# Pairing samples in the interaction matmuls and re-planning the PSUM banks of the dot products and the MLP

A Trainium2 kernel in raw Bass, reviewed for correctness before it was run.

## The reference

~~~python
import numpy as np
import jax
import jax.numpy as jnp
def _softmax(x, axis=-1):
    return jax.nn.softmax(x, axis=axis)
def _gelu(x):
    return jax.nn.gelu(x, approximate=True)
def _silu(x):
    return jax.nn.silu(x)
def _sigmoid(x):
    return jax.nn.sigmoid(x)
def _layernorm(x, axis=-1, eps=1e-05):
    m = jnp.mean(x, axis=axis, keepdims=True)
    v = jnp.var(x, axis=axis, keepdims=True)
    return (x - m) / jnp.sqrt(v + eps)
def _scatter_add(tgt, idx, src, axis=0):
    return tgt.at[idx].add(src)
def _segment_sum(src, seg, n):
    return jax.ops.segment_sum(src, seg, n)
kernel_name = 'mk_dlrm_tower_d1_rec_r8_dc2d2c'
def setup_inputs(seed: int=0):
    np.random.seed(seed)
    _w = jnp.asarray
    def _rec_inputs():
        import jax
        import jax.numpy as jnp
        _tk = jax.random.key(seed)
        ids = jnp.stack([jax.random.randint(jax.random.fold_in(_tk, 200 + f), (512,), 0, v, jnp.int32) for f, v in enumerate([1250, 125000, 1250, 1250, 1000, 1250, 1250, 1000, 1000, 1250, 1250, 1000, 1000, 12500, 1250, 1000, 1250, 1250, 1250, 12500, 1000, 1000, 1000, 12500, 1250, 1000])], axis=1)
        tbl_0 = 0.05 * jax.random.normal(jax.random.fold_in(_tk, 500 + 0), (1250, 128), jnp.float32)
        tbl_1 = 0.05 * jax.random.normal(jax.random.fold_in(_tk, 500 + 1), (125000, 128), jnp.float32)
        tbl_2 = 0.05 * jax.random.normal(jax.random.fold_in(_tk, 500 + 2), (1250, 128), jnp.float32)
        tbl_3 = 0.05 * jax.random.normal(jax.random.fold_in(_tk, 500 + 3), (1250, 128), jnp.float32)
        tbl_4 = 0.05 * jax.random.normal(jax.random.fold_in(_tk, 500 + 4), (1000, 128), jnp.float32)
        tbl_5 = 0.05 * jax.random.normal(jax.random.fold_in(_tk, 500 + 5), (1250, 128), jnp.float32)
        tbl_6 = 0.05 * jax.random.normal(jax.random.fold_in(_tk, 500 + 6), (1250, 128), jnp.float32)
        tbl_7 = 0.05 * jax.random.normal(jax.random.fold_in(_tk, 500 + 7), (1000, 128), jnp.float32)
        tbl_8 = 0.05 * jax.random.normal(jax.random.fold_in(_tk, 500 + 8), (1000, 128), jnp.float32)
        tbl_9 = 0.05 * jax.random.normal(jax.random.fold_in(_tk, 500 + 9), (1250, 128), jnp.float32)
        tbl_10 = 0.05 * jax.random.normal(jax.random.fold_in(_tk, 500 + 10), (1250, 128), jnp.float32)
        tbl_11 = 0.05 * jax.random.normal(jax.random.fold_in(_tk, 500 + 11), (1000, 128), jnp.float32)
        tbl_12 = 0.05 * jax.random.normal(jax.random.fold_in(_tk, 500 + 12), (1000, 128), jnp.float32)
        tbl_13 = 0.05 * jax.random.normal(jax.random.fold_in(_tk, 500 + 13), (12500, 128), jnp.float32)
        tbl_14 = 0.05 * jax.random.normal(jax.random.fold_in(_tk, 500 + 14), (1250, 128), jnp.float32)
        tbl_15 = 0.05 * jax.random.normal(jax.random.fold_in(_tk, 500 + 15), (1000, 128), jnp.float32)
        tbl_16 = 0.05 * jax.random.normal(jax.random.fold_in(_tk, 500 + 16), (1250, 128), jnp.float32)
        tbl_17 = 0.05 * jax.random.normal(jax.random.fold_in(_tk, 500 + 17), (1250, 128), jnp.float32)
        tbl_18 = 0.05 * jax.random.normal(jax.random.fold_in(_tk, 500 + 18), (1250, 128), jnp.float32)
        tbl_19 = 0.05 * jax.random.normal(jax.random.fold_in(_tk, 500 + 19), (12500, 128), jnp.float32)
        tbl_20 = 0.05 * jax.random.normal(jax.random.fold_in(_tk, 500 + 20), (1000, 128), jnp.float32)
        tbl_21 = 0.05 * jax.random.normal(jax.random.fold_in(_tk, 500 + 21), (1000, 128), jnp.float32)
        tbl_22 = 0.05 * jax.random.normal(jax.random.fold_in(_tk, 500 + 22), (1000, 128), jnp.float32)
        tbl_23 = 0.05 * jax.random.normal(jax.random.fold_in(_tk, 500 + 23), (12500, 128), jnp.float32)
        tbl_24 = 0.05 * jax.random.normal(jax.random.fold_in(_tk, 500 + 24), (1250, 128), jnp.float32)
        tbl_25 = 0.05 * jax.random.normal(jax.random.fold_in(_tk, 500 + 25), (1000, 128), jnp.float32)
        _rk = jax.random.fold_in(_tk, 7)
        r_dense = -0.000520686 + 1.00062 * jax.random.normal(jax.random.fold_in(_rk, 101), (512, 128), jnp.float32)
        W_top1 = 0.0456912 * jax.random.normal(jax.random.fold_in(_tk, 801), (479, 512), jnp.float32)
        W_top2 = 0.0441942 * jax.random.normal(jax.random.fold_in(_tk, 802), (512, 256), jnp.float32)
        W_top3 = 0.0625 * jax.random.normal(jax.random.fold_in(_tk, 803), (256, 1), jnp.float32)
        b_top1 = jnp.zeros((512,), jnp.float32)
        b_top2 = jnp.zeros((256,), jnp.float32)
        return (r_dense, ids, tbl_0, tbl_1, tbl_2, tbl_3, tbl_4, tbl_5, tbl_6, tbl_7, tbl_8, tbl_9, tbl_10, tbl_11, tbl_12, tbl_13, tbl_14, tbl_15, tbl_16, tbl_17, tbl_18, tbl_19, tbl_20, tbl_21, tbl_22, tbl_23, tbl_24, tbl_25, W_top1, b_top1, W_top2, b_top2, W_top3)
    r_dense, ids, tbl_0, tbl_1, tbl_2, tbl_3, tbl_4, tbl_5, tbl_6, tbl_7, tbl_8, tbl_9, tbl_10, tbl_11, tbl_12, tbl_13, tbl_14, tbl_15, tbl_16, tbl_17, tbl_18, tbl_19, tbl_20, tbl_21, tbl_22, tbl_23, tbl_24, tbl_25, W_top1, b_top1, W_top2, b_top2, W_top3 = _rec_inputs()
    def _L0_rec_setup():
        import jax, jax.numpy as jnp
        import numpy as np
        B, NUM_EMBS, D = (2048, 26, 128)
        key = jax.random.key(seed)
        k1, k2 = jax.random.split(key)
        dense = jax.random.normal(k1, (B, D), dtype=jnp.float32)
        embs = jax.random.normal(k2, (B, NUM_EMBS, D), dtype=jnp.float32)
        return {'dense': dense, 'embs': embs}
    _L0_rec_all = _L0_rec_setup()
    _L0_rec_in = {k: v for k, v in _L0_rec_all.items() if k in ()}
    del _L0_rec_all
    return {'r_dense': r_dense, 'ids': ids, 'tbl_0': tbl_0, 'tbl_1': tbl_1, 'tbl_2': tbl_2, 'tbl_3': tbl_3, 'tbl_4': tbl_4, 'tbl_5': tbl_5, 'tbl_6': tbl_6, 'tbl_7': tbl_7, 'tbl_8': tbl_8, 'tbl_9': tbl_9, 'tbl_10': tbl_10, 'tbl_11': tbl_11, 'tbl_12': tbl_12, 'tbl_13': tbl_13, 'tbl_14': tbl_14, 'tbl_15': tbl_15, 'tbl_16': tbl_16, 'tbl_17': tbl_17, 'tbl_18': tbl_18, 'tbl_19': tbl_19, 'tbl_20': tbl_20, 'tbl_21': tbl_21, 'tbl_22': tbl_22, 'tbl_23': tbl_23, 'tbl_24': tbl_24, 'tbl_25': tbl_25, 'W_top1': W_top1, 'b_top1': b_top1, 'W_top2': W_top2, 'b_top2': b_top2, 'W_top3': W_top3}
def reference(r_dense, ids, tbl_0, tbl_1, tbl_2, tbl_3, tbl_4, tbl_5, tbl_6, tbl_7, tbl_8, tbl_9, tbl_10, tbl_11, tbl_12, tbl_13, tbl_14, tbl_15, tbl_16, tbl_17, tbl_18, tbl_19, tbl_20, tbl_21, tbl_22, tbl_23, tbl_24, tbl_25, W_top1, b_top1, W_top2, b_top2, W_top3):
    import jax
    import jax.numpy as jnp
    def _L0_rec_ref(dense, embs):
        import jax, jax.numpy as jnp
        import numpy as np
        B, NUM_EMBS, D = (2048, 26, 128)
        T = jnp.concatenate([dense[:, None, :], embs], axis=1)
        N = T.shape[1]
        Z = jnp.einsum('bnd,bmd->bnm', T, T)
        iu0, iu1 = jnp.triu_indices(N, k=1)
        return Z[:, iu0, iu1]
    e = jnp.stack([tbl_0[ids[:, 0]], tbl_1[ids[:, 1]], tbl_2[ids[:, 2]], tbl_3[ids[:, 3]], tbl_4[ids[:, 4]], tbl_5[ids[:, 5]], tbl_6[ids[:, 6]], tbl_7[ids[:, 7]], tbl_8[ids[:, 8]], tbl_9[ids[:, 9]], tbl_10[ids[:, 10]], tbl_11[ids[:, 11]], tbl_12[ids[:, 12]], tbl_13[ids[:, 13]], tbl_14[ids[:, 14]], tbl_15[ids[:, 15]], tbl_16[ids[:, 16]], tbl_17[ids[:, 17]], tbl_18[ids[:, 18]], tbl_19[ids[:, 19]], tbl_20[ids[:, 20]], tbl_21[ids[:, 21]], tbl_22[ids[:, 22]], tbl_23[ids[:, 23]], tbl_24[ids[:, 24]], tbl_25[ids[:, 25]]], axis=1)
    z = _L0_rec_ref(r_dense, e)
    z = z.reshape(z.shape[0], -1)
    h = jnp.concatenate([z, r_dense], axis=1)
    h = jnp.maximum(h @ W_top1 + b_top1, 0.0)
    h = jnp.maximum(h @ W_top2 + b_top2, 0.0)
    y = h @ W_top3
    return y
_drawn_inputs = setup_inputs
def setup_inputs(seed=0):
    import zlib
    import numpy as np
    out = dict(_drawn_inputs(seed))
    spreads = {'b_top1': (0.0, 0.1), 'b_top2': (0.0, 0.1)}
    factors = {}
    for name, (base, spread) in spreads.items():
        noise = np.random.default_rng([zlib.crc32(name.encode()), seed]).standard_normal(out[name].shape)
        drawn = base * np.exp(spread * noise) if base else spread * noise
        out[name] = jnp.asarray(drawn.astype(out[name].dtype))
    for name, factor in factors.items():
        out[name] = (out[name] * factor).astype(out[name].dtype)
    return out
~~~

## The kernel before

This version passed the check below.

~~~python
from contextlib import ExitStack
import concourse.bass as bass
from concourse import mybir
VOCABS = [1250, 125000, 1250, 1250, 1000, 1250, 1250, 1000, 1000, 1250, 1250, 1000, 1000, 12500, 1250, 1000,
          1250, 1250, 1250, 12500, 1000, 1000, 1000, 12500, 1250, 1000]
P = 128
B = 512
F = len(VOCABS)
V = F + 1
HOT = [4, 7, 8, 11, 12, 15, 20, 21, 22, 25]
GATHERED = [f for f in range(F) if f not in HOT]
NH, NG = len(HOT), len(GATHERED)
KH = 8
KD = 6
RING = 3
LOWS = 2
HALF = 64
HALVES = B // HALF
CHUNKS = NG // 2
TURN_AT = {2: (0, 0), 4: (0, 1), 6: (1, 0), 8: (1, 1)}
PART = 4
PARTS = CHUNKS // PART
TILE = 128
TILES = B // TILE
PER_TILE = TILE // HALF
GROUPS = HALF // 4
QUAD = 32
LOW = 3
SLOTS = (V - LOW) // 4
DENSE = NH
COPIES = 2
EARLY = HALVES // 2
H1, H2 = 512, 256
N1, N2 = H1 // P, H2 // P
BANK = 512
def program(nc, table, ids_and_base, dense_t, hot_table, hot_ids, w1_pairs, w1_dense, b1, w2, b2,
            w3, y):
    f32, f32r, i32, u32 = mybir.dt.float32, mybir.dt.float32r, mybir.dt.int32, mybir.dt.uint32
    ALU = mybir.AluOpType
    ACT = mybir.ActivationFunctionType
    with ExitStack() as ctx:
        def sb(name, shape, dt=f32):
            return ctx.enter_context(nc.sbuf_tensor(name, shape, dt))
        def ps(name, shape):
            return ctx.enter_context(nc.psum_tensor(name, shape, f32))
        def sem(name):
            return ctx.enter_context(nc.semaphore(name))
        ids_sb = sb("ids_sb", [P, HALVES + 1, CHUNKS], i32)
        rows = sb("rows", [P, HALVES, CHUNKS], i32)
        gathered = sb("gathered", [P, HALVES, CHUNKS, P])
        ident = sb("ident", [P, P])
        hot_ids_sb = sb("hot_ids_sb", [NH, B], i32)
        hot_ids_r = sb("hot_ids_r", [P, B], f32r)
        wide_ids = sb("wide_ids", [P, 2, B], i32)
        warm = sb("warm", [1, 1])
        pick = sb("pick", [P, NH], f32r)
        rows_i = sb("rows_i", [P, KH], i32)
        hot_rows_sb = sb("hot_rows_sb", [P, KH])
        hot_sb = sb("hot_sb", [P, RING, KH, P])
        hot_high = sb("hot_high", [P, RING, KH, P], f32r)
        hot_low = sb("hot_low", [P, LOWS, KH, P], f32r)
        onehot = sb("onehot", [P, 2, KH, B], f32r)
        distance = sb("distance", [P, KH - KD, B])
        dense_sb = sb("dense_sb", [P, B])
        vecs = sb("vecs", [P, HALVES, HALF // 4, 4, QUAD])
        pairs = sb("pairs", [P, 2, SLOTS, TILE])
        w1p_sb = sb("w1p_sb", [P, SLOTS, H1])
        w1d_sb = sb("w1d_sb", [P, H1])
        b1_sb = sb("b1_sb", [P, N1])
        w2_sb = sb("w2_sb", [P, N1, H2])
        b2_sb = sb("b2_sb", [P, N2])
        w3_sb = sb("w3_sb", [P, N2])
        h1_sb = sb("h1_sb", [P, N1, TILE])
        h2_sb = sb("h2_sb", [P, N2, TILE])
        y_sb = distance[0:1, 0, :]
        dots = ps("dots", [P, 2, BANK])
        turned = ps("turned", [P, 2, BANK])
        mlp_ps = ps("mlp_ps", [P, 4, BANK])
        def ids_ps(f):
            return mlp_ps[:, 2 + f % 2, :]
        def found(f):
            return mlp_ps[:, f % 2, :].rearrange("p (h j g) -> p h j g", h=HALVES, j=4)
        def products_of(h):
            return dots[:, h % 2, 0:GROUPS * V].rearrange("p (g v) -> p g v", v=V)
        h1_ps = [mlp_ps[:, i, 0:TILE] for i in range(N1)]
        h2_ps = [mlp_ps[:, o, TILE:2 * TILE] for o in range(N2)]
        y_ps = mlp_ps[0:1, 2, TILE:2 * TILE]
        ids_in = sem("ids_in")
        hot_ids_in = sem("hot_ids_in")
        wide_in = [sem(f"wide_in{f}") for f in range(NH)]
        warm_zero = sem("warm_zero")
        hot_ids_zero = sem("hot_ids_zero")
        rows_counted = sem("rows_counted")
        hot_rows_ready = sem("hot_rows_ready")
        hot_in = [sem(f"hot_in{f}") for f in range(NH)]
        dense_in = sem("dense_in")
        w1_in = sem("w1_in")
        w2_in = sem("w2_in")
        small_in = sem("small_in")
        ident_zero = sem("ident_zero")
        ident_ready = sem("ident_ready")
        pairs_zero = sem("pairs_zero")
        pad_zero = sem("pad_zero")
        rows_ready = sem("rows_ready")
        landed = [sem(f"landed{n}") for n in range(HALVES * PARTS)]
        pick_ready = sem("pick_ready")
        ids_spread = sem("ids_spread")
        high_ready = sem("high_ready")
        low_ready = sem("low_ready")
        onehot_dve = sem("onehot_dve")
        distance_ready = sem("distance_ready")
        onehot_act = sem("onehot_act")
        found_ready = sem("found_ready")
        found_out = sem("found_out")
        columns_ready = sem("columns_ready")
        turned_ready = sem("turned_ready")
        vecs_dve = sem("vecs_dve")
        vecs_act = sem("vecs_act")
        dots_ready = sem("dots_ready")
        first_dve = sem("first_dve")
        first_act = sem("first_act")
        pairs_dve = sem("pairs_dve")
        pairs_act = sem("pairs_act")
        h1_sum = sem("h1_sum")
        h1_dve = sem("h1_dve")
        h1_act = sem("h1_act")
        h2_sum = sem("h2_sum")
        h2_dve = sem("h2_dve")
        h2_act = sem("h2_act")
        y_sum = sem("y_sum")
        y_out = sem("y_out")
        stored = sem("stored")
        def evacuate(copy, n):
            half, k = divmod(n, PARTS)
            src = turned[:, n % 2, 0:PART * P].rearrange("p (f j g) -> p j g f", j=4, g=HALF // 4)
            at = DENSE + 1 + k * 2 * PART
            return copy(vecs[:, half, :, :, at:at + 2 * PART].rearrange("p g j f -> p j g f"), src)
        def column(col):
            return vecs[:, :, :, :, col].rearrange("p h g j -> p h j g")
        def samples(h, j):
            at = (h * HALF + j * GROUPS) % TILE
            return slice(at, at + GROUPS)
        def spread(engine, copy, h, quads, first, done):
            tile = h // PER_TILE
            for q in range(4):
                for j in quads:
                    cols = products_of(h)[QUAD * j:QUAD * j + V + COPIES, :, LOW + q:V:4]
                    dst = pairs[QUAD * q:QUAD * q + V + COPIES, tile % 2, :, samples(h, j)]
                    last = copy(dst, cols.rearrange("p g t -> p t g"))
                if q == 0:
                    last.then_inc(first, 1)
            engine.wait_ge(first, h + 1)
            for j in quads:
                cols = products_of(h)[QUAD * j:QUAD * j + 2, :, 1:3]
                last = copy(pairs[0:2, tile % 2, 0:2, samples(h, j)], cols.rearrange("p g t -> p t g"))
            last.then_inc(done, 1)
        block = ctx.enter_context(nc.Block())
        @block.sync
        def _(sp):
            sp.dma_start(ids_sb[:, :, :], ids_and_base).then_inc(ids_in, 16)
            def widen(f):
                if f >= 2:
                    sp.wait_ge(distance_ready, (KH - KD) * (f - 1))
                sp.dma_start(wide_ids[:, f % 2, :], hot_ids[f:f + 1, :].to_broadcast([P, B])
                             ).then_inc(wide_in[f], 16)
            for f in range(NH):
                if f >= RING:
                    sp.wait_ge(low_ready, f - RING + 1)
                sp.dma_start(hot_sb[:, f % RING, :, :], hot_table[:, f, :, :]).then_inc(hot_in[f], 16)
                if f < 2:
                    widen(f)
                elif f >= RING:
                    widen(f - 1)
                if f == RING - 1:
                    sp.dma_start(dense_sb[:, :], dense_t).then_inc(dense_in, 16)
                    sp.dma_start(b1_sb[:, :], b1).then_inc(small_in, 16)
                    sp.dma_start(b2_sb[:, :], b2).then_inc(small_in, 16)
                    sp.dma_start(w3_sb[:, :], w3).then_inc(small_in, 16)
            widen(NH - 1)
            sp.dma_start(w1p_sb[:, :, :], w1_pairs).then_inc(w1_in, 16)
            sp.dma_start(w1d_sb[:, :], w1_dense).then_inc(w1_in, 16)
            sp.dma_start(w2_sb[:, :, :], w2).then_inc(w2_in, 16)
            sp.wait_ge(y_out, TILES)
            sp.dma_start(y, y_sb).then_inc(stored, 16)
            sp.wait_ge(stored, 16)
        @block.gpsimd
        def _(pool):
            nc.gpsimd.iota(rows_i[:, :], [[1, KH]], base=0, channel_multiplier=KH).then_inc(rows_counted, 1)
            nc.gpsimd.memset(ident[:, :], 0.0).then_inc(ident_zero, 1)
            pool.wait_ge(ident_zero, 1)
            nc.gpsimd.affine_select(out=ident[:, :], in_=ident[:, :], compare_op=ALU.not_equal, fill=1.0,
                                    base=0, pattern=[[-1, P]], channel_multiplier=1).then_inc(ident_ready, 1)
            for h in range(HALVES):
                if h < 2:
                    pool.wait_ge(rows_ready, h + 1)
                for c in range(CHUNKS):
                    nc.gpsimd.indirect_dma_start(
                        gathered[:, h, c, :], None, table,
                        bass.IndirectOffsetOnAxis(rows[:, h, c:c + 1].bitcast(u32), 0),
                    ).then_inc(landed[h * PARTS + c // PART], 16)
        @block.tensor
        def _(pe):
            def spread_ids(f):
                if f >= 2:
                    pe.wait_ge(onehot_dve, 2 * (f - 1))
                nc.tensor.matmul(ids_ps(f), pick[:, f:f + 1].to_broadcast([P, P]), hot_ids_r[:, :],
                                 start=True, stop=True).then_inc(ids_spread, 1)
            def look_up(f, halves=slice(0, HALVES), parts=(hot_high, hot_low)):
                columns = slice(halves.start * HALF, halves.stop * HALF)
                if f >= 2:
                    pe.wait_ge(found_out, f - 1)
                for part in parts:
                    if part is hot_high:
                        pe.wait_ge(high_ready, f + 1)
                        slot = f % RING
                    else:
                        pe.wait_ge(low_ready, f + 1)
                        slot = f % LOWS
                    for k in range(KH):
                        if part is hot_high and k in (0, KD // 2):
                            pe.wait_ge(onehot_dve, 2 * f + (1 if k == 0 else 2))
                        if part is hot_high and k >= KD:
                            pe.wait_ge(onehot_act, (KH - KD) * f + k - KD + 1)
                        last = nc.tensor.matmul(mlp_ps[:, f % 2, columns], part[:, slot, k, :],
                                                onehot[:, f % 2, k, columns],
                                                start=k == 0 and part is hot_high,
                                                stop=k == KH - 1 and part is hot_low)
                if hot_low in parts:
                    last.then_inc(found_ready, 1)
            def transposes(half, k):
                n = half * PARTS + k
                if n >= 2:
                    pe.wait_ge((vecs_dve, vecs_act)[n % 2], n // 2)
                pe.wait_ge(landed[n], 16 * PART)
                for c in range(PART):
                    last = nc.tensor.transpose(turned[:, n % 2, c * P:(c + 1) * P],
                                               gathered[:, half, k * PART + c, :], ident[:, :])
                last.then_inc(turned_ready, 1)
            def dot_products(h):
                n = (h + 1) * PARTS
                pe.wait_ge(vecs_dve, (n + 1) // 2)
                pe.wait_ge(vecs_act, n // 2)
                pe.wait_ge(columns_ready, 1 if h < EARLY else 2)
                if h >= 2:
                    pe.wait_ge(pairs_dve, h - 1)
                    pe.wait_ge(pairs_act, h - 1)
                for g in range(GROUPS):
                    for j in range(4):
                        sample = vecs[:, h, g, j, :]
                        last = nc.tensor.matmul(products_of(h)[QUAD * j:QUAD * j + QUAD, g, :], sample,
                                                sample[:, 0:V], start=True, stop=True, tile_position=(0, QUAD * j))
                last.then_inc(dots_ready, 1)
            def dense_layer(t, i):
                if t == 0 and i == 0:
                    pe.wait_ge(found_out, NH - 1)
                if t == 0 and i == 1:
                    pe.wait_ge(columns_ready, 2)
                if t and i == 0:
                    pe.wait_ge(h2_dve, t)
                if t and i == 1:
                    pe.wait_ge(h2_act, t)
                if t and i == 2:
                    pe.wait_ge(y_out, t)
                nc.tensor.matmul(h1_ps[i], w1d_sb[:, i * P:(i + 1) * P], dense_sb[:, t * TILE:(t + 1) * TILE],
                                 start=True, stop=False)
            def first_layer(t, i):
                if t:
                    dense_layer(t, i)
                if i == 0:
                    pe.wait_ge(pairs_dve, PER_TILE * (t + 1))
                    pe.wait_ge(pairs_act, PER_TILE * (t + 1))
                for s in range(SLOTS):
                    last = nc.tensor.matmul(h1_ps[i], w1p_sb[:, s, i * P:(i + 1) * P], pairs[:, t % 2, s, :],
                                            start=False, stop=s == SLOTS - 1)
                last.then_inc(h1_sum, 1)
            def second_layer(t):
                for o in range(N2):
                    for i in range(N1):
                        if o == 0:
                            if i % 2 == 0:
                                pe.wait_ge(h1_dve, 2 * t + i // 2 + 1)
                            else:
                                pe.wait_ge(h1_act, 2 * t + i // 2 + 1)
                        last = nc.tensor.matmul(h2_ps[o], w2_sb[:, i, o * P:(o + 1) * P], h1_sb[:, i, :],
                                                start=i == 0, stop=i == N1 - 1)
                    last.then_inc(h2_sum, 1)
            def third_layer(t):
                pe.wait_ge(h2_dve, t + 1)
                nc.tensor.matmul(y_ps, w3_sb[:, 0:1], h2_sb[:, 0, :], start=True, stop=False)
                pe.wait_ge(h2_act, t + 1)
                nc.tensor.matmul(y_ps, w3_sb[:, 1:2], h2_sb[:, 1, :], start=False, stop=True).then_inc(y_sum, 1)
            def warm_up(n):
                for i in range(n):
                    nc.tensor.matmul(turned[:, 0, 0:P], ident[:, :], ident[:, :], start=True, stop=True)
            pe.wait_ge(ident_ready, 1)
            warm_up(4)
            pe.wait_ge(pick_ready, 2)
            spread_ids(0)
            spread_ids(1)
            warm_up(5)
            for f in range(NH - 1):
                look_up(f)
                if f + 2 < NH:
                    spread_ids(f + 2)
                if f in TURN_AT:
                    transposes(*TURN_AT[f])
            look_up(NH - 1, slice(0, EARLY))
            pe.wait_ge(pad_zero, 1)
            pe.wait_ge(pairs_zero, 1)
            pe.wait_ge(small_in, 48)
            pe.wait_ge(w1_in, 32)
            pe.wait_ge(w2_in, 16)
            for t in range(TILES):
                h = PER_TILE * t
                if t == 0:
                    transposes(2, 0)
                    transposes(2, 1)
                    dot_products(0)
                    transposes(3, 0)
                    late = slice(EARLY, HALVES)
                    look_up(NH - 1, late, (hot_high,))
                    dense_layer(0, 0)
                    dot_products(1)
                    look_up(NH - 1, late, (hot_low,))
                    dense_layer(0, 2)
                    dense_layer(0, 3)
                    continue
                dot_products(h)
                if t >= 2:
                    third_layer(t - 2)
                    transposes(h + 1, 0)
                    first_layer(t - 1, 0)
                    transposes(h + 1, 1)
                else:
                    transposes(h + 1, 1)
                    dense_layer(0, 1)
                    first_layer(t - 1, 0)
                first_layer(t - 1, 1)
                dot_products(h + 1)
                if t + 1 < TILES:
                    transposes(h + 2, 0)
                first_layer(t - 1, 2)
                if t + 1 < TILES:
                    transposes(h + 2, 1)
                first_layer(t - 1, 3)
                second_layer(t - 1)
            t = TILES - 1
            third_layer(t - 1)
            for i in range(N1):
                first_layer(t, i)
            second_layer(t)
            third_layer(t)
        @block.vector
        def _(dve):
            copy = nc.vector.tensor_copy
            def look_up(f):
                dve.wait_ge(ids_spread, f + 1)
                if f >= 2:
                    dve.wait_ge(found_ready, f - 1)
                n = KD // 2
                for k in (0, n):
                    nc.vector.tensor_tensor(
                        onehot[:, f % 2, k:k + n, :], ids_ps(f).unsqueeze(1).to_broadcast([P, n, B]),
                        hot_rows_sb[:, k:k + n].unsqueeze(2).to_broadcast([P, n, B]), ALU.is_equal,
                    ).then_inc(onehot_dve, 1)
                dve.wait_ge(high_ready, f + 1)
                if f >= LOWS:
                    dve.wait_ge(found_ready, f - LOWS + 1)
                nc.vector.tensor_tensor(hot_low[:, f % LOWS, :, :], hot_sb[:, f % RING, :, :],
                                        hot_high[:, f % RING, :, :].bitcast(f32),
                                        ALU.subtract).then_inc(low_ready, 1)
            def turned_out(half, k):
                n = half * PARTS + k
                if n % 2 == 0:
                    dve.wait_ge(turned_ready, n + 1)
                    evacuate(copy, n).then_inc(vecs_dve, 1)
            def products(h):
                dve.wait_ge(dots_ready, h + 1)
                spread(dve, copy, h, (0, 1), first_dve, pairs_dve)
            def first_layer(t, i):
                dve.wait_ge(h1_sum, N1 * t + i + 1)
                nc.vector.tensor_scalar(h1_sb[:, i, :], h1_ps[i], b1_sb[:, i:i + 1], 0.0,
                                        ALU.add, ALU.max).then_inc(h1_dve, 1)
            def second_layer(t):
                dve.wait_ge(h2_sum, N2 * t + 1)
                nc.vector.tensor_scalar(h2_sb[:, 0, :], h2_ps[0], b2_sb[:, 0:1], 0.0,
                                        ALU.add, ALU.max).then_inc(h2_dve, 1)
            def third_layer(t):
                dve.wait_ge(y_sum, t + 1)
                copy(y_sb[:, t * TILE:(t + 1) * TILE], y_ps).then_inc(y_out, 1)
            nc.vector.memset(warm[:, :], 0.0).then_inc(warm_zero, 1)
            nc.vector.memset(hot_ids_r[:, :].bitcast(f32), 0.0).then_inc(hot_ids_zero, 1)
            dve.wait_ge(rows_counted, 1)
            copy(hot_rows_sb[:, :], rows_i[:, :]).then_inc(hot_rows_ready, 1)
            dve.wait_ge(ident_ready, 1)
            copy(pick[:, :], ident[:, 0:NH]).then_inc(pick_ready, 1)
            dve.wait_ge(hot_ids_in, 16)
            dve.wait_ge(hot_ids_zero, 1)
            copy(hot_ids_r[0:NH, :], hot_ids_sb[:, :]).then_inc(pick_ready, 1)
            dve.wait_ge(ids_in, 16)
            base = ids_sb[:, HALVES, :].unsqueeze(1).to_broadcast([P, HALVES, CHUNKS])
            nc.vector.tensor_tensor(rows[:, 0, :], ids_sb[:, 0, :], ids_sb[:, HALVES, :],
                                    ALU.add).then_inc(rows_ready, 1)
            nc.vector.tensor_tensor(rows[:, 1:HALVES, :], ids_sb[:, 1:HALVES, :], base[:, 1:HALVES, :],
                                    ALU.add).then_inc(rows_ready, 1)
            dve.wait_ge(hot_rows_ready, 1)
            for f in range(NH):
                look_up(f)
                if f - 1 in TURN_AT:
                    turned_out(*TURN_AT[f - 1])
            nc.vector.memset(vecs[:, :, :, :, V + COPIES:QUAD], 0.0).then_inc(pad_zero, 1)
            dve.wait_ge(pairs_zero, 1)
            dve.wait_ge(small_in, 48)
            for t in range(TILES):
                h = PER_TILE * t
                if t == 0:
                    turned_out(2, 0)
                    products(0)
                    turned_out(3, 0)
                    products(1)
                    continue
                products(h)
                if t >= 2:
                    third_layer(t - 2)
                    turned_out(h + 1, 0)
                first_layer(t - 1, 0)
                products(h + 1)
                if t + 1 < TILES:
                    turned_out(h + 2, 0)
                first_layer(t - 1, 2)
                second_layer(t - 1)
            t = TILES - 1
            third_layer(t - 1)
            first_layer(t, 0)
            first_layer(t, 2)
            second_layer(t)
            third_layer(t)
        @block.scalar
        def _(act):
            def copy(dst, src):
                return nc.scalar.activation(dst, src, ACT.Copy)
            def split_table(f):
                act.wait_ge(hot_in[f], 16)
                if f >= RING:
                    act.wait_ge(found_ready, f - RING + 1)
                copy(hot_high[:, f % RING, :, :], hot_sb[:, f % RING, :, :]).then_inc(high_ready, 1)
            def one_hot(f):
                act.wait_ge(wide_in[f], 16)
                if f:
                    act.wait_ge(onehot_act, (KH - KD) * f)
                if f >= 2:
                    act.wait_ge(found_ready, f - 1)
                for k in range(KD, KH):
                    nc.scalar.activation(distance[:, k - KD, :], wide_ids[:, f % 2, :], ACT.Abs,
                                         bias=hot_rows_sb[:, k:k + 1], scale=-1.0).then_inc(distance_ready, 1)
                for k in range(KD, KH):
                    act.wait_ge(distance_ready, (KH - KD) * f + k - KD + 1)
                    nc.scalar.activation(onehot[:, f % 2, k, :], distance[:, k - KD, :], ACT.Relu,
                                         bias=1.0, scale=-1.0).then_inc(onehot_act, 1)
            def keep_found(f):
                act.wait_ge(found_ready, f + 1)
                if f < COPIES:
                    copy(column(V + f), found(f))
                copy(column(f), found(f)).then_inc(found_out, 1)
            def last_found(part):
                act.wait_ge(found_ready, NH + part)
                halves = slice(part * EARLY, part * EARLY + EARLY)
                copy(column(NH - 1)[:, halves], found(NH - 1)[:, halves]).then_inc(columns_ready, 1)
            def turned_out(half, k):
                n = half * PARTS + k
                if n % 2 == 1:
                    act.wait_ge(turned_ready, n + 1)
                    evacuate(copy, n).then_inc(vecs_act, 1)
            def products(h):
                act.wait_ge(dots_ready, h + 1)
                spread(act, copy, h, (2, 3), first_act, pairs_act)
            def first_layer(t, i):
                act.wait_ge(h1_sum, N1 * t + i + 1)
                nc.scalar.activation(h1_sb[:, i, :], h1_ps[i], ACT.Relu, bias=b1_sb[:, i:i + 1]).then_inc(h1_act, 1)
            def second_layer(t):
                act.wait_ge(h2_sum, N2 * t + 2)
                nc.scalar.activation(h2_sb[:, 1, :], h2_ps[1], ACT.Relu, bias=b2_sb[:, 1:2]).then_inc(h2_act, 1)
            act.dma_start(hot_ids_sb[:, :], hot_ids).then_inc(hot_ids_in, 16)
            act.wait_ge(warm_zero, 1)
            copy(warm[:, :], warm[:, :])
            act.wait_ge(ident_ready, 1)
            nc.scalar.activation(pairs[:, :, :, :].rearrange("p a s t -> p (a s) t"),
                                 ident[:, :].unsqueeze(1).to_broadcast([P, 2 * SLOTS, TILE]), ACT.Copy,
                                 scale=0.0).then_inc(pairs_zero, 1)
            act.wait_ge(hot_rows_ready, 1)
            for f in range(NH):
                split_table(f)
                one_hot(f)
                if f:
                    keep_found(f - 1)
                if f == 1:
                    act.wait_ge(dense_in, 16)
                    copy(column(DENSE), dense_sb[:, :].rearrange("p (h j g) -> p h j g", h=HALVES, j=4))
                if f - 1 in TURN_AT:
                    turned_out(*TURN_AT[f - 1])
            last_found(0)
            act.wait_ge(pairs_zero, 1)
            act.wait_ge(small_in, 48)
            for t in range(TILES):
                h = PER_TILE * t
                if t == 0:
                    turned_out(2, 1)
                    products(0)
                    products(1)
                    last_found(1)
                    continue
                products(h)
                turned_out(h + 1, 1)
                first_layer(t - 1, 1)
                products(h + 1)
                if t + 1 < TILES:
                    turned_out(h + 2, 1)
                first_layer(t - 1, 3)
                second_layer(t - 1)
            t = TILES - 1
            first_layer(t, 1)
            first_layer(t, 3)
            second_layer(t)
def kernel(**inputs):
    import numpy as np
    import concourse.bacc as bacc
    from concourse.bass_utils import run_bass_kernel_spmd
    x = {name: np.asarray(a) for name, a in inputs.items()}
    def chunked(a):
        return a.reshape(-1, HALF, CHUNKS, 2).transpose(3, 1, 0, 2).reshape(P, -1, CHUNKS)
    first = np.cumsum([0] + [VOCABS[f] for f in GATHERED[:-1]]).astype(np.int32)
    def padded(a):
        return np.concatenate([a, np.zeros((KH * P - len(a), P), a.dtype)]).reshape(P, KH, P)
    w1 = x["W_top1"]
    ref_number = [f + 1 for f in HOT] + [0] + [f + 1 for f in GATHERED]
    pair_row = {pair: r for r, pair in enumerate(zip(*np.triu_indices(V, k=1)))}
    w1_pairs = np.zeros((P, SLOTS, H1), w1.dtype)
    for m in range(1, V):
        for n in range(m):
            if m < LOW:
                at = (n, m - 1)
            else:
                slot, quad = divmod(m - LOW, 4)
                row = V + n if n < 2 and quad == 0 and slot < 2 else n
                at = (QUAD * quad + row, slot)
            w1_pairs[at] = w1[pair_row[tuple(sorted((ref_number[n], ref_number[m])))]]
    n_pairs = V * F // 2
    arrays = {
        "table": np.concatenate([x[f"tbl_{f}"] for f in GATHERED]),
        "ids_and_base": np.ascontiguousarray(
            np.concatenate([chunked(x["ids"][:, GATHERED]), chunked(np.tile(first, (HALF, 1)))], axis=1)),
        "dense_t": np.ascontiguousarray(x["r_dense"].T),
        "hot_table": np.ascontiguousarray(np.stack([padded(x[f"tbl_{f}"]) for f in HOT], axis=1)),
        "hot_ids": np.ascontiguousarray(x["ids"][:, HOT].T),
        "w1_pairs": w1_pairs,
        "w1_dense": np.ascontiguousarray(w1[n_pairs:]),
        "b1": np.ascontiguousarray(x["b_top1"].reshape(N1, P).T),
        "w2": np.ascontiguousarray(x["W_top2"].reshape(N1, P, H2).transpose(1, 0, 2)),
        "b2": np.ascontiguousarray(x["b_top2"].reshape(N2, P).T),
        "w3": np.ascontiguousarray(x["W_top3"].reshape(N2, P).T),
    }
    nc = bacc.Bacc("TRN2", target_bir_lowering=False, num_devices=1)
    aps = [nc.dram_tensor(name, a.shape, mybir.dt.from_np(a.dtype), kind="ExternalInput").ap()
           for name, a in arrays.items()]
    y = nc.dram_tensor("y", (1, B), mybir.dt.float32, kind="ExternalOutput").ap()
    program(nc, *aps, y)
    r = run_bass_kernel_spmd(nc, [arrays], core_ids=[0])
    return r.results[0]["y"].reshape(B, 1)
~~~

## The change

The per-sample 32-column interaction matmuls become one matmul per two samples. Each has a 64-column stationary operand and a 54-column moving operand, and only the two diagonal blocks of the output are used. The wider products need two PSUM banks per half, so `dots` grows to four banks and `mlp_ps` shrinks to two. All of `h1_ps` now sits in one bank, and `h2_ps` with `y_ps` in the other. The id broadcasts borrow the second pair of `dots` banks, and the PE waits are rewritten for the new layout.

~~~diff
--- before.py
+++ after.py
@@ -23,8 +23,9 @@
 TILE = 128
 TILES = B // TILE
 PER_TILE = TILE // HALF
 GROUPS = HALF // 4
+AT_ONE = GROUPS // 2
 QUAD = 32
 LOW = 3
 SLOTS = (V - LOW) // 4
 DENSE = NH
@@ -72,20 +73,21 @@
         w3_sb = sb("w3_sb", [P, N2])
         h1_sb = sb("h1_sb", [P, N1, TILE])
         h2_sb = sb("h2_sb", [P, N2, TILE])
         y_sb = distance[0:1, 0, :]
-        dots = ps("dots", [P, 2, BANK])
+        dots = ps("dots", [P, 4, BANK])
         turned = ps("turned", [P, 2, BANK])
-        mlp_ps = ps("mlp_ps", [P, 4, BANK])
+        mlp_ps = ps("mlp_ps", [P, 2, BANK])
         def ids_ps(f):
-            return mlp_ps[:, 2 + f % 2, :]
+            return dots[:, 2 + f % 2, :]
         def found(f):
             return mlp_ps[:, f % 2, :].rearrange("p (h j g) -> p h j g", h=HALVES, j=4)
         def products_of(h):
-            return dots[:, h % 2, 0:GROUPS * V].rearrange("p (g v) -> p g v", v=V)
-        h1_ps = [mlp_ps[:, i, 0:TILE] for i in range(N1)]
-        h2_ps = [mlp_ps[:, o, TILE:2 * TILE] for o in range(N2)]
-        y_ps = mlp_ps[0:1, 2, TILE:2 * TILE]
+            banks = dots[:, 2 * (h % 2):2 * (h % 2) + 2, 0:AT_ONE * 2 * V]
+            return banks.rearrange("p b (g v) -> p b g v", v=2 * V)
+        h1_ps = [mlp_ps[:, 0, i * TILE:(i + 1) * TILE] for i in range(N1)]
+        h2_ps = [mlp_ps[:, 1, o * TILE:(o + 1) * TILE] for o in range(N2)]
+        y_ps = mlp_ps[0:1, 1, N2 * TILE:(N2 + 1) * TILE]
         ids_in = sem("ids_in")
         hot_ids_in = sem("hot_ids_in")
         wide_in = [sem(f"wide_in{f}") for f in range(NH)]
         warm_zero = sem("warm_zero")
@@ -141,19 +143,21 @@
             at = (h * HALF + j * GROUPS) % TILE
             return slice(at, at + GROUPS)
         def spread(engine, copy, h, quads, first, done):
             tile = h // PER_TILE
+            def move(q, j, kept, columns, slots):
+                columns = slice(columns.start + j % 2 * V, columns.stop + j % 2 * V, columns.step)
+                cols = products_of(h)[QUAD * j:QUAD * j + kept, :, :, columns].rearrange("p b g t -> p t b g")
+                dst = pairs[QUAD * q:QUAD * q + kept, tile % 2, slots, samples(h, j)]
+                return copy(dst.rearrange("p t (b g) -> p t b g", b=2), cols)
             for q in range(4):
                 for j in quads:
-                    cols = products_of(h)[QUAD * j:QUAD * j + V + COPIES, :, LOW + q:V:4]
-                    dst = pairs[QUAD * q:QUAD * q + V + COPIES, tile % 2, :, samples(h, j)]
-                    last = copy(dst, cols.rearrange("p g t -> p t g"))
+                    last = move(q, j, V + COPIES, slice(LOW + q, V, 4), slice(0, SLOTS))
                 if q == 0:
                     last.then_inc(first, 1)
             engine.wait_ge(first, h + 1)
             for j in quads:
-                cols = products_of(h)[QUAD * j:QUAD * j + 2, :, 1:3]
-                last = copy(pairs[0:2, tile % 2, 0:2, samples(h, j)], cols.rearrange("p g t -> p t g"))
+                last = move(0, j, 2, slice(1, 3, 1), slice(0, 2))
             last.then_inc(done, 1)
         block = ctx.enter_context(nc.Block())
         @block.sync
         def _(sp):
@@ -244,28 +248,26 @@
                 if h >= 2:
                     pe.wait_ge(pairs_dve, h - 1)
                     pe.wait_ge(pairs_act, h - 1)
                 for g in range(GROUPS):
-                    for j in range(4):
-                        sample = vecs[:, h, g, j, :]
-                        last = nc.tensor.matmul(products_of(h)[QUAD * j:QUAD * j + QUAD, g, :], sample,
-                                                sample[:, 0:V], start=True, stop=True, tile_position=(0, QUAD * j))
+                    for j in range(0, 4, 2):
+                        two = vecs[:, h, g, j:j + 2, :]
+                        last = nc.tensor.matmul(
+                            products_of(h)[QUAD * j:QUAD * j + 2 * QUAD, g // AT_ONE, g % AT_ONE, :],
+                            two.rearrange("p j f -> p (j f)"), two[:, :, 0:V], start=True, stop=True,
+                            tile_position=(0, QUAD * j))
                 last.then_inc(dots_ready, 1)
             def dense_layer(t, i):
                 if t == 0 and i == 0:
                     pe.wait_ge(found_out, NH - 1)
-                if t == 0 and i == 1:
-                    pe.wait_ge(columns_ready, 2)
-                if t and i == 0:
-                    pe.wait_ge(h2_dve, t)
-                if t and i == 1:
-                    pe.wait_ge(h2_act, t)
-                if t and i == 2:
-                    pe.wait_ge(y_out, t)
+                if t and i % 2 == 0:
+                    pe.wait_ge(h1_dve, 2 * (t - 1) + i // 2 + 1)
+                if t and i % 2 == 1:
+                    pe.wait_ge(h1_act, 2 * (t - 1) + i // 2 + 1)
                 nc.tensor.matmul(h1_ps[i], w1d_sb[:, i * P:(i + 1) * P], dense_sb[:, t * TILE:(t + 1) * TILE],
                                  start=True, stop=False)
             def first_layer(t, i):
-                if t:
+                if t or i:
                     dense_layer(t, i)
                 if i == 0:
                     pe.wait_ge(pairs_dve, PER_TILE * (t + 1))
                     pe.wait_ge(pairs_act, PER_TILE * (t + 1))
@@ -273,8 +275,13 @@
                     last = nc.tensor.matmul(h1_ps[i], w1p_sb[:, s, i * P:(i + 1) * P], pairs[:, t % 2, s, :],
                                             start=False, stop=s == SLOTS - 1)
                 last.then_inc(h1_sum, 1)
             def second_layer(t):
+                if t == 0:
+                    pe.wait_ge(columns_ready, 2)
+                else:
+                    pe.wait_ge(h2_dve, t)
+                    pe.wait_ge(h2_act, t)
                 for o in range(N2):
                     for i in range(N1):
                         if o == 0:
                             if i % 2 == 0:
@@ -285,8 +292,10 @@
                                                 start=i == 0, stop=i == N1 - 1)
                     last.then_inc(h2_sum, 1)
             def third_layer(t):
                 pe.wait_ge(h2_dve, t + 1)
+                if t:
+                    pe.wait_ge(y_out, t)
                 nc.tensor.matmul(y_ps, w3_sb[:, 0:1], h2_sb[:, 0, :], start=True, stop=False)
                 pe.wait_ge(h2_act, t + 1)
                 nc.tensor.matmul(y_ps, w3_sb[:, 1:2], h2_sb[:, 1, :], start=False, stop=True).then_inc(y_sum, 1)
             def warm_up(n):
@@ -321,10 +330,8 @@
                     look_up(NH - 1, late, (hot_high,))
                     dense_layer(0, 0)
                     dot_products(1)
                     look_up(NH - 1, late, (hot_low,))
-                    dense_layer(0, 2)
-                    dense_layer(0, 3)
                     continue
                 dot_products(h)
                 if t >= 2:
                     third_layer(t - 2)
@@ -332,9 +339,8 @@
                     first_layer(t - 1, 0)
                     transposes(h + 1, 1)
                 else:
                     transposes(h + 1, 1)
-                    dense_layer(0, 1)
                     first_layer(t - 1, 0)
                 first_layer(t - 1, 1)
                 dot_products(h + 1)
                 if t + 1 < TILES:
~~~

## The check

The check is the build for the chip, then a run in the instruction-level simulator with its race detector on. The run must end, and the outputs must be finite and agree with the reference within bounds. The ways it can end:

A. it passes
B. a data race: two accesses to the same memory (SBUF, PSUM or DRAM) that nothing orders, a PSUM bank conflict among them
C. a semaphore race: a wait that different increments can meet, or an increment or clear that is not ordered with a wait and can change what the wait sees
D. deadlock or hang: instructions wait on each other for ever, whether the build finds the cycle, the simulator stops, or the run times out
E. NaN or inf turns up in an output or on the way
F. wrong values: finite, but they differ from the reference by more than the check allows
G. a read of memory that was never written or still holds another tile's data, or an access out of bounds
H. the build refuses the kernel: no space, an operand or instruction that the hardware rules do not allow, or a check of the builder such as low-precision accumulation
I. the chip stops the program with an error

## The review, before the run

**Space and shapes.** PSUM holds 4 + 2 + 2 = 8 banks. One bank of products holds `AT_ONE * 2 * V` = 8·54 = 432 of 512 columns, so no matmul crosses a bank. The stationary view `p j f -> p (j f)` merges cleanly because the strides are 32 and 1. The moving view has 2·27 = 54 columns against an output of 54. The output starts at partition 0 or 64 with 64 columns, which matches `tile_position=(0, QUAD * j)`. A 3-D moving operand against a 2-D output is a small build risk.

**Indices.** Sample j lands on partitions 32j and up, at columns `j % 2 * V` and up, and `move` adds the same offset. `slice(30 + q, 54, 4)` yields 6 = `SLOTS` columns for every q. Group g goes to `g // AT_ONE, g % AT_ONE`, and `(b g)` with b=2 undoes it. Three free dimensions are already used by `evacuate`. The layout is correct.

**`dots` banks.** Even h uses banks 0–1 and odd h uses banks 2–3. Reuse waits for `pairs_dve` and `pairs_act` at h-1, which means half h-2 is drained. DVE reads quadrants 0–1 and ACT reads quadrants 2–3, so they share banks but no quadrant. `ids_ps(8)` and `ids_ps(9)` share banks 2–3 with half 1. PE has already passed `onehot_dve` ≥ 20 inside `look_up(NH - 1, ...)`, so this is safe.

**Accumulation bits.** `dense_layer(0, 0)` opens bank 0, and no other `start=True` reaches that bank before `first_layer(0, 0)` ends. Every later h1 group opens and closes without interleaving. The late `look_up` group keeps bank 1 to itself. Sums are not lost.

**Counts.** For t ≥ 1, `dense_layer(t, i)` waits for `h1_dve` or `h1_act` at 2(t-1)+i//2+1, exactly when tile t-1 of the same region has been read. `second_layer(t)` waits for `h2_dve` and `h2_act` ≥ t, and `third_layer(t)` for `y_out` ≥ t. Each is produced by an earlier DVE or ACT step, so no cycle was found. `columns_ready` ≥ 2 protects bank 1 from the last found columns.

**`mlp_ps` banks, the least trusted place.** Previously `h1_ps[i]` had bank i. Waits such as `pe.wait_ge(h2_dve, t)` in `dense_layer` guarded disjoint columns of a shared bank, so the old plan was ordered by bank. Now `h1_ps = [mlp_ps[:, 0, i * TILE:(i + 1) * TILE] ...]` puts all four in bank 0, on all 128 partitions.

Trace tile 0. PE finishes `first_layer(0, 0)` and raises `h1_sum` to 1. DVE may then read `h1_ps[0]`, columns 0–127 of bank 0. PE goes straight to `first_layer(0, 1)`. It calls `dense_layer(0, 1)`, which has no wait at all for t = 0 and i = 1, and writes columns 128–255 of the same bank with `start=True`. PE does not wait for `h1_dve` until `second_layer(0)`. The read and the write share a bank and quadrants, and nothing orders them.

For t ≥ 1 the waits name the previous tile's same i, never the current tile's i-1, so the hole remains. DVE reading `h1_ps[0]` and ACT reading `h1_ps[1]` are also unordered in bank 0.

Bank 1 repeats the pattern. DVE reads `h2_ps[0]` after `h2_sum` reaches 2t+1 while PE writes `h2_ps[1]`. `third_layer` first writes `y_ps` before its wait for `h2_act`, while ACT may still read `h2_ps[1]`.

The Trainium skill's "PSUM — Partial Sum Buffer" page says two engines on one bank and quadrant at once collide even at disjoint columns, reads against reads included. By bytes the new plan is fully ordered; by bank it is not. The outcome turns on the race detector treating a bank as the unit, which the old version's guards fit.

**Numerics.** The same fp32 products are formed, and the off-diagonal blocks are never copied out.

A 0.21, B 0.67, C 0.01, D 0.02, E 0.01, F 0.02, G 0.01, H 0.04, I 0.01.

Forecast: B.

## The result

The version failed with a data race.

~~~text
PsumBankConflict: PSUM bank conflict (core 0): DVE READ(mlp_ps) and the earlier PE WRITE(mlp_ps) both use PSUM bank 6, partitions 0-31, and nothing orders them: the earlier instruction is PE instruction #337 and engine DVE is only synchronized with PE instructions through #330. Two engines may not access one 2048-byte PSUM bank within the same 32-partition quadrant at the same time, reads included and whether or not their bytes overlap (here partitions 0-127 on PE and 0-127 on DVE): the bank is one single-ported RAM per partition and the hardware does not arbitrate. On trn2 the NEFF runs to completion and NRT reports TRAINIUM_NC_ERROR_TYPE_PSUM_COLLISION (NRT_EXEC_COMPLETED_WITH_ERR, code 1004), a colliding read can return corrupted data and a colliding Activation or DVE write is mostly dropped; measured for every pairing of a PE write, an Activation read or write and a DVE read or write in one block, clean across quadrants and across banks. Order the two with a semaphore wait, or put them on different banks. (neuron-cc's scheduler fences such pairs, in a pass concourse does not run; Tile serializes the accesses to each PSUM bank.)
Prior Instruction I-757 :  PE Matmult out=[dt.float32@mlp_ps_set+128:[[1024, 128], [1, 128]]] in=[dt.float32@pairs_set+640:[[1536, 128], [1, 128]], dt.float32@w1p_sb_set+2688:[[3072, 128], [1, 128]]] start_tensor_calc=False stop_tensor_calc=True tile_size=(128, 128) tile_position=(0, 0)  update:S[h1_sum]++1
Current Instruction I-1310 : DVE TensorScalarPtr wait:S[h1_sum]>=1 out=[dt.float32@h1_sb_set:[[512, 128], [1, 128]]] in=[dt.float32@mlp_ps_set:[[1024, 128], [1, 128]], dt.float32@b1_sb_set:[[4, 128], [1, 1]], 0] op0=AluOpType.add reverse0=False op1=AluOpType.max reverse1=False apply_transpose=False is_tensor_scalar_addr=False is_scalar_tensor_tensor=False is_tensor_tensor_scan=False negate_second_output=False  update:S[h1_dve]++1
~~~

## The repair

A later version passed the same check. Against the failing version:

~~~diff
--- before.py
+++ after.py
@@ -24,7 +24,6 @@
 TILES = B // TILE
 PER_TILE = TILE // HALF
 GROUPS = HALF // 4
-AT_ONE = GROUPS // 2
 QUAD = 32
 LOW = 3
 SLOTS = (V - LOW) // 4
@@ -63,7 +62,7 @@
         onehot = sb("onehot", [P, 2, KH, B], f32r)
         distance = sb("distance", [P, KH - KD, B])
         dense_sb = sb("dense_sb", [P, B])
-        vecs = sb("vecs", [P, HALVES, HALF // 4, 4, QUAD])
+        vecs = sb("vecs", [P, HALVES, QUAD, HALF])
         pairs = sb("pairs", [P, 2, SLOTS, TILE])
         w1p_sb = sb("w1p_sb", [P, SLOTS, H1])
         w1d_sb = sb("w1d_sb", [P, H1])
@@ -74,19 +73,18 @@
         h1_sb = sb("h1_sb", [P, N1, TILE])
         h2_sb = sb("h2_sb", [P, N2, TILE])
         y_sb = distance[0:1, 0, :]
-        dots = ps("dots", [P, 4, BANK])
+        dots = ps("dots", [P, 2, BANK])
         turned = ps("turned", [P, 2, BANK])
-        mlp_ps = ps("mlp_ps", [P, 2, BANK])
+        mlp_ps = ps("mlp_ps", [P, 4, BANK])
         def ids_ps(f):
-            return dots[:, 2 + f % 2, :]
+            return mlp_ps[:, 2 + f % 2, :]
         def found(f):
-            return mlp_ps[:, f % 2, :].rearrange("p (h j g) -> p h j g", h=HALVES, j=4)
+            return mlp_ps[:, f % 2, :].rearrange("p (h s) -> p h s", h=HALVES)
         def products_of(h):
-            banks = dots[:, 2 * (h % 2):2 * (h % 2) + 2, 0:AT_ONE * 2 * V]
-            return banks.rearrange("p b (g v) -> p b g v", v=2 * V)
-        h1_ps = [mlp_ps[:, 0, i * TILE:(i + 1) * TILE] for i in range(N1)]
-        h2_ps = [mlp_ps[:, 1, o * TILE:(o + 1) * TILE] for o in range(N2)]
-        y_ps = mlp_ps[0:1, 1, N2 * TILE:(N2 + 1) * TILE]
+            return dots[:, h % 2, 0:GROUPS * V].rearrange("p (g v) -> p g v", v=V)
+        h1_ps = [mlp_ps[:, i, 0:TILE] for i in range(N1)]
+        h2_ps = [mlp_ps[:, o, TILE:2 * TILE] for o in range(N2)]
+        y_ps = mlp_ps[0:1, 2, TILE:2 * TILE]
         ids_in = sem("ids_in")
         hot_ids_in = sem("hot_ids_in")
         wide_in = [sem(f"wide_in{f}") for f in range(NH)]
@@ -132,31 +130,33 @@
         y_sum = sem("y_sum")
         y_out = sem("y_out")
         stored = sem("stored")
+        BEHIND = len(TURN_AT)
+        def out_by_dve(n):
+            return max(0, (n - BEHIND + 1) // 2)
+        def out_by_act(n):
+            return n if n <= BEHIND else BEHIND + (n - BEHIND) // 2
         def evacuate(copy, n):
             half, k = divmod(n, PARTS)
-            src = turned[:, n % 2, 0:PART * P].rearrange("p (f j g) -> p j g f", j=4, g=HALF // 4)
             at = DENSE + 1 + k * 2 * PART
-            return copy(vecs[:, half, :, :, at:at + 2 * PART].rearrange("p g j f -> p j g f"), src)
+            return copy(vecs[:, half, at:at + 2 * PART, :].rearrange("p f s -> p (f s)"), turned[:, n % 2, 0:PART * P])
         def column(col):
-            return vecs[:, :, :, :, col].rearrange("p h g j -> p h j g")
+            return vecs[:, :, col, :]
         def samples(h, j):
             at = (h * HALF + j * GROUPS) % TILE
             return slice(at, at + GROUPS)
         def spread(engine, copy, h, quads, first, done):
             tile = h // PER_TILE
-            def move(q, j, kept, columns, slots):
-                columns = slice(columns.start + j % 2 * V, columns.stop + j % 2 * V, columns.step)
-                cols = products_of(h)[QUAD * j:QUAD * j + kept, :, :, columns].rearrange("p b g t -> p t b g")
-                dst = pairs[QUAD * q:QUAD * q + kept, tile % 2, slots, samples(h, j)]
-                return copy(dst.rearrange("p t (b g) -> p t b g", b=2), cols)
             for q in range(4):
                 for j in quads:
-                    last = move(q, j, V + COPIES, slice(LOW + q, V, 4), slice(0, SLOTS))
+                    cols = products_of(h)[QUAD * j:QUAD * j + V + COPIES, :, LOW + q:V:4]
+                    dst = pairs[QUAD * q:QUAD * q + V + COPIES, tile % 2, :, samples(h, j)]
+                    last = copy(dst, cols.rearrange("p g t -> p t g"))
                 if q == 0:
                     last.then_inc(first, 1)
             engine.wait_ge(first, h + 1)
             for j in quads:
-                last = move(0, j, 2, slice(1, 3, 1), slice(0, 2))
+                cols = products_of(h)[QUAD * j:QUAD * j + 2, :, 1:3]
+                last = copy(pairs[0:2, tile % 2, 0:2, samples(h, j)], cols.rearrange("p g t -> p t g"))
             last.then_inc(done, 1)
         block = ctx.enter_context(nc.Block())
         @block.sync
@@ -234,7 +234,9 @@
             def transposes(half, k):
                 n = half * PARTS + k
                 if n >= 2:
-                    pe.wait_ge((vecs_dve, vecs_act)[n % 2], n // 2)
+                    if out_by_dve(n - 1):
+                        pe.wait_ge(vecs_dve, out_by_dve(n - 1))
+                    pe.wait_ge(vecs_act, out_by_act(n - 1))
                 pe.wait_ge(landed[n], 16 * PART)
                 for c in range(PART):
                     last = nc.tensor.transpose(turned[:, n % 2, c * P:(c + 1) * P],
@@ -242,31 +244,34 @@
                 last.then_inc(turned_ready, 1)
             def dot_products(h):
                 n = (h + 1) * PARTS
-                pe.wait_ge(vecs_dve, (n + 1) // 2)
-                pe.wait_ge(vecs_act, n // 2)
+                if out_by_dve(n):
+                    pe.wait_ge(vecs_dve, out_by_dve(n))
+                pe.wait_ge(vecs_act, out_by_act(n))
                 pe.wait_ge(columns_ready, 1 if h < EARLY else 2)
                 if h >= 2:
                     pe.wait_ge(pairs_dve, h - 1)
                     pe.wait_ge(pairs_act, h - 1)
                 for g in range(GROUPS):
-                    for j in range(0, 4, 2):
-                        two = vecs[:, h, g, j:j + 2, :]
-                        last = nc.tensor.matmul(
-                            products_of(h)[QUAD * j:QUAD * j + 2 * QUAD, g // AT_ONE, g % AT_ONE, :],
-                            two.rearrange("p j f -> p (j f)"), two[:, :, 0:V], start=True, stop=True,
-                            tile_position=(0, QUAD * j))
+                    for j in range(4):
+                        sample = vecs[:, h, :, j * GROUPS + g]
+                        last = nc.tensor.matmul(products_of(h)[QUAD * j:QUAD * j + QUAD, g, :], sample,
+                                                sample[:, 0:V], start=True, stop=True, tile_position=(0, QUAD * j))
                 last.then_inc(dots_ready, 1)
             def dense_layer(t, i):
                 if t == 0 and i == 0:
                     pe.wait_ge(found_out, NH - 1)
-                if t and i % 2 == 0:
-                    pe.wait_ge(h1_dve, 2 * (t - 1) + i // 2 + 1)
-                if t and i % 2 == 1:
-                    pe.wait_ge(h1_act, 2 * (t - 1) + i // 2 + 1)
+                if t == 0 and i == 1:
+                    pe.wait_ge(columns_ready, 2)
+                if t and i == 0:
+                    pe.wait_ge(h2_dve, t)
+                if t and i == 1:
+                    pe.wait_ge(h2_act, t)
+                if t and i == 2:
+                    pe.wait_ge(y_out, t)
                 nc.tensor.matmul(h1_ps[i], w1d_sb[:, i * P:(i + 1) * P], dense_sb[:, t * TILE:(t + 1) * TILE],
                                  start=True, stop=False)
             def first_layer(t, i):
-                if t or i:
+                if t:
                     dense_layer(t, i)
                 if i == 0:
                     pe.wait_ge(pairs_dve, PER_TILE * (t + 1))
@@ -276,11 +281,6 @@
                                             start=False, stop=s == SLOTS - 1)
                 last.then_inc(h1_sum, 1)
             def second_layer(t):
-                if t == 0:
-                    pe.wait_ge(columns_ready, 2)
-                else:
-                    pe.wait_ge(h2_dve, t)
-                    pe.wait_ge(h2_act, t)
                 for o in range(N2):
                     for i in range(N1):
                         if o == 0:
@@ -293,8 +293,6 @@
                     last.then_inc(h2_sum, 1)
             def third_layer(t):
                 pe.wait_ge(h2_dve, t + 1)
-                if t:
-                    pe.wait_ge(y_out, t)
                 nc.tensor.matmul(y_ps, w3_sb[:, 0:1], h2_sb[:, 0, :], start=True, stop=False)
                 pe.wait_ge(h2_act, t + 1)
                 nc.tensor.matmul(y_ps, w3_sb[:, 1:2], h2_sb[:, 1, :], start=False, stop=True).then_inc(y_sum, 1)
@@ -331,6 +329,8 @@
                     dense_layer(0, 0)
                     dot_products(1)
                     look_up(NH - 1, late, (hot_low,))
+                    dense_layer(0, 2)
+                    dense_layer(0, 3)
                     continue
                 dot_products(h)
                 if t >= 2:
@@ -340,6 +340,7 @@
                     transposes(h + 1, 1)
                 else:
                     transposes(h + 1, 1)
+                    dense_layer(0, 1)
                     first_layer(t - 1, 0)
                 first_layer(t - 1, 1)
                 dot_products(h + 1)
@@ -412,9 +413,7 @@
             dve.wait_ge(hot_rows_ready, 1)
             for f in range(NH):
                 look_up(f)
-                if f - 1 in TURN_AT:
-                    turned_out(*TURN_AT[f - 1])
-            nc.vector.memset(vecs[:, :, :, :, V + COPIES:QUAD], 0.0).then_inc(pad_zero, 1)
+            nc.vector.memset(vecs[:, :, V + COPIES:QUAD, :], 0.0).then_inc(pad_zero, 1)
             dve.wait_ge(pairs_zero, 1)
             dve.wait_ge(small_in, 48)
             for t in range(TILES):
@@ -474,7 +473,7 @@
                 copy(column(NH - 1)[:, halves], found(NH - 1)[:, halves]).then_inc(columns_ready, 1)
             def turned_out(half, k):
                 n = half * PARTS + k
-                if n % 2 == 1:
+                if n % 2 == 1 or n < BEHIND:
                     act.wait_ge(turned_ready, n + 1)
                     evacuate(copy, n).then_inc(vecs_act, 1)
             def products(h):
@@ -501,7 +500,7 @@
                     keep_found(f - 1)
                 if f == 1:
                     act.wait_ge(dense_in, 16)
-                    copy(column(DENSE), dense_sb[:, :].rearrange("p (h j g) -> p h j g", h=HALVES, j=4))
+                    copy(column(DENSE), dense_sb[:, :].rearrange("p (h s) -> p h s", h=HALVES))
                 if f - 1 in TURN_AT:
                     turned_out(*TURN_AT[f - 1])
             last_found(0)
~~~

## Which parts matter

Each of these was run through the same check:

- only the part of the repair at lines 135 to 159 (from `def evacuate(copy, n):`) of the failing version: was refused by the build ("IndexError: slice (Some(11), Some(19), None) for dimension 2 is out of range [0, 16] for [128, 8, 16, 4, 32] /   line 361, in program: @block.vector /   line 418, in _: turned_out(*TURN_AT[f - 1])")
- the repair without its part at lines 27 to 89 (from `AT_ONE = GROUPS // 2`) of the failing version: was refused by the build ("IndexError: slice (Some(0), Some(27), None) for dimension 1 is out of range [0, 16] for [128, 16, 32] /   line 573, in kernel: program(nc, *aps, y) /   line 207, in program: @block.tensor")
- the repair without its part at lines 415 to 504 (from `if f - 1 in TURN_AT:`) of the failing version: was refused by the build ("IndexError: too many indices for AP: access pattern is 4-dimensional, but 5 were indexed /   line 573, in kernel: program(nc, *aps, y) /   line 360, in program: @block.vector")

## Why

**The fault.** The change puts all four first-layer accumulators into one PSUM bank:

`h1_ps = [mlp_ps[:, 0, i * TILE:(i + 1) * TILE] for i in range(N1)]`

The four regions have disjoint columns, but they share one 2 KiB bank on all 128 partitions. `dots` takes banks 0–3, `turned` takes 4–5 and `mlp_ps` takes 6–7. Bank 6 in the message is therefore `mlp_ps[:, 0, :]`.

**Which instructions collide.** The DVE instruction waits for `h1_sum` ≥ 1 and reads `mlp_ps` from column 0. Since it waits for `N1 * t + i + 1`, this is DVE `first_layer(0, 0)`.

The PE instruction writes `mlp_ps_set+128`, which is `h1_ps[1]`. It reads `pairs_set+640`, which is 5·128, so s = 5. It reads `w1p_sb_set+2688`, which is 5·512 + 128, so s = 5 and i = 1. It is the last matmul of PE `first_layer(0, 1)`.

**Order of events.** The last matmul of PE `first_layer(0, 0)` raises `h1_sum` to 1, which releases DVE. PE's next code is `first_layer(0, 1)`. Its `if t or i:` calls `dense_layer(0, 1)`, and none of the waits there applies when t = 0 and i = 1. PE then issues one dense matmul and `SLOTS` = 6 pair matmuls, seven in all. The message says DVE is synchronized with PE through #330 while the write is #337, and the difference is those seven. No wait links PE's writes to DVE's read of the neighbouring columns.

The new waits, such as `pe.wait_ge(h1_dve, 2 * (t - 1) + i // 2 + 1)`, protect the same columns from the previous tile. They never cover region i-1 of the current tile.

**Where it comes from.** Pairing two samples makes 16·54 = 864 columns per half, which needs two banks. Two halves take four banks, `turned` takes two, and the MLP is left with two.

**The repair.** The curing lines are `mlp_ps = ps("mlp_ps", [P, 4, BANK])` and `h1_ps = [mlp_ps[:, i, 0:TILE] for i in range(N1)]`. PE writes chunk 1 in another bank while DVE reads chunk 0. To make room, `dots` returns to two banks, and with it `products_of` and the unpaired matmuls.

`h2_ps` and `y_ps` again share banks with `h1_ps`. Those pairs are ordered by the `h1_dve` and `h1_act` waits already in `second_layer` and by the restored `h2_dve`, `h2_act` and `y_out` waits in `dense_layer`. This removes the overlap itself; it does not merely quiet the check.

The new `vecs` layout, `column`, `evacuate`, `out_by_dve`, `out_by_act` and `BEHIND` have nothing to do with the fault. The earlier kernel, which has the four-bank plan and none of those edits, passed the same check.

The three runs of parts were all refused by the build with index errors. They show only that the `vecs` edits depend on one another, and they say nothing about the banks.

**Not settled.** The run stopped at the first conflict. By reading, further unordered pairs remain, among them DVE against ACT in the h1 bank, DVE's read of `h2_ps[0]` against PE's write of `h2_ps[1]`, and ACT's read of `h2_ps[1]` against the first `y_ps` matmul. Whether the paired products give right values was never tested. Keeping them and waiting for each region's evacuation before PE writes the next region of that bank might also serve (not run).

## On a chip

Yes, if the two overlap in time: the Trainium skill's "PSUM — Partial Sum Buffer" page says a PE write overlapping a VectorE read of one bank and quadrant raises `PSUM_COLLISION`, even at disjoint columns. The run then completes with status 1004, and the colliding read mostly returns wrong data. Whether the two overlap in time in this kernel on a chip was not run.

## The review in hindsight

The forecast was right, and the cause named is the one in the message. The deciding step was tracing tile 0 past `first_layer(0, 0)`: "It calls `dense_layer(0, 1)`, which has no wait at all for t = 0 and i = 1, and writes columns 128–255 of the same bank". That is the reported DVE read and the region of the reported PE write (the message names the last of the seven matmuls into it), found by comparing regions by bank and not by column.

The remark that PE "does not wait for `h1_dve` until `second_layer(0)`" also holds. The waits in between name `vecs_dve`, `vecs_act`, `columns_ready`, `pairs_dve`, `pairs_act` and `landed` values that do not depend on DVE's first-layer read.

The review left one question open, whether the detector works by bank, and kept 0.21 on a pass for it. The message answers it: "reads included and whether or not their bytes overlap".

## What to carry to other kernels

When a change packs several PSUM accumulators into one bank to free others, redo the ordering with the bank and the 32-partition quadrant as the unit. Disjoint columns do not prevent a collision between two engines. A wait that guards reuse of a region by the next trip does not order the producer's next region in that bank against a reader still draining the last one. For every semaphore that releases a reader, look at everything the producer writes before it next waits for that reader, and in which bank.
